# A change to a kernel

A Trainium2 kernel in Tile for eight cores. Each change is traced through the code before it is run; then its result is given, and at the end why.

## The inputs

From the reference program:

~~~python
kernel_name = 'mk_seq_postln_d1_jaxref_r4_2e2900'
~~~

The reference program's inputs, by name, type and shape, before any split over the cores:

~~~text
L0_attn_x: bfloat16 [8, 512, 256]
L0_attn_w_q: bfloat16 [256, 256]
L0_attn_b_q: bfloat16 [256]
L0_attn_w_k: bfloat16 [256, 256]
L0_attn_b_k: bfloat16 [256]
L0_attn_w_v: bfloat16 [256, 256]
L0_attn_b_v: bfloat16 [256]
L0_attn_w_o: bfloat16 [256, 256]
L0_attn_b_o: bfloat16 [256]
L0_ffn_router_w: bfloat16 [7, 256]
L0_ffn_routing_bias: bfloat16 [7]
L0_ffn_sw1: bfloat16 [704, 256]
L0_ffn_sw2: bfloat16 [256, 704]
L0_ffn_sw3: bfloat16 [704, 256]
L0_ffn_ew1: bfloat16 [7, 704, 256]
L0_ffn_ew2: bfloat16 [7, 256, 704]
L0_ffn_ew3: bfloat16 [7, 704, 256]
~~~

## The kernel

This version passes the check below.

~~~python
import math
from contextlib import ExitStack
from concourse import bass, mybir
from concourse.libnrt import PhysicalAddress, get_dma_mask_from_physical, logical_to_physical_core_id
AX = ("core_a", "core_b", "hbm")
F32 = mybir.dt.float32
BF16 = mybir.dt.bfloat16
I32 = mybir.dt.int32
ACT = mybir.ActivationFunctionType
ALU = mybir.AluOpType
X = mybir.AxisListType.X
ET = mybir.EngineType
LSAT = 24 * math.log(2)
GROUPS = [list(range(8))]
def input_shard_spec():
    return {"L0_attn_x": (AX, None, None)}
def kernel(tc, ins, outs):
    nc = tc.nc
    out = outs[0][:]
    ins = {k: v[:] for k, v in ins.items()}
    P = 128
    NE = 7
    x_d = ins["L0_attn_x"]
    with (
        tc.sbuf_pool(name="const", bufs=1) as cp,
        tc.sbuf_pool(name="alias", bufs=1) as ap_,
        tc.sbuf_pool(name="work", bufs=2) as wp,
        tc.sbuf_pool(name="pt", bufs=4) as ptp,
        tc.sbuf_pool(name="ln2", bufs=4) as l2p,
        tc.psum_pool(name="big", bufs=2) as bigp,
        tc.psum_pool(name="one", bufs=4) as onep,
    ):
        def big(dtype=F32):
            return bigp.tile([P, 1024], F32, name="big")
        def one(dtype=F32):
            n = 512 if dtype == F32 else 1024
            return onep.tile([P, n], dtype, name="one")
        xn = cp.tile([P, 4, 256], BF16, name="xn")
        wq = cp.tile([P, 2, 256], BF16, name="wq")
        wk = cp.tile([P, 2, 256], BF16, name="wk")
        wv = cp.tile([P, 2, 256], BF16, name="wv")
        wo = cp.tile([P, 2, 256], BF16, name="wo")
        bqk = cp.tile([P, 4], BF16, name="bqk")
        bvr = cp.tile([1, 256], BF16, name="bvr")
        bob = cp.tile([P, 256], BF16, name="bob")
        rwn = cp.tile([NE, 256], BF16, name="rwn")
        rbb = cp.tile([P, NE], BF16, name="rbb")
        wn1 = cp.tile([88, 8, 256], BF16, name="wn1")
        wn3 = cp.tile([88, 8, 256], BF16, name="wn3")
        wn2 = cp.tile([P, 2, 768], BF16, name="wn2")
        nc.vector.memset(wn2[:, :, 704:768], 0.0)
        nc.sync.dma_start(out=xn[:], in_=x_d[0].rearrange("(t p) c -> p t c", p=P))
        nc.scalar.dma_start(out=wk[:], in_=ins["L0_attn_w_k"].rearrange("(k p) n -> p k n", p=P))
        nc.scalar.dma_start(out=wq[:], in_=ins["L0_attn_w_q"].rearrange("(k p) n -> p k n", p=P))
        nc.scalar.dma_start(out=bqk[:, 0:2], in_=ins["L0_attn_b_q"].rearrange("(m p) -> p m", p=P))
        nc.scalar.dma_start(out=bqk[:, 2:4], in_=ins["L0_attn_b_k"].rearrange("(m p) -> p m", p=P))
        pid = nc.sync.partition_id()
        ex = ((7 - pid) * 7) // 8
        def load_ffn(n1, n3, n2):
            nc.sync.dma_start(out=wn1[:], in_=n1.rearrange("(j p) c -> p j c", p=88))
            nc.sync.dma_start(out=wn3[:], in_=n3.rearrange("(j p) c -> p j c", p=88))
            nc.sync.dma_start(out=wn2[:, :, 0:704], in_=n2.rearrange("(k p) i -> p k i", p=P))
        with tc.If(pid == 7) as cmp:
            load_ffn(ins["L0_ffn_sw1"], ins["L0_ffn_sw3"], ins["L0_ffn_sw2"])
        with cmp.Else():
            load_ffn(*(ins[k][bass.ds(ex, 1)].rearrange("o a b -> (o a) b")
                       for k in ("L0_ffn_ew1", "L0_ffn_ew3", "L0_ffn_ew2")))
        nc.scalar.dma_start(out=wv[:], in_=ins["L0_attn_w_v"].rearrange("(k p) n -> p k n", p=P))
        nc.scalar.dma_start(out=wo[:], in_=ins["L0_attn_w_o"].rearrange("(k p) n -> p k n", p=P))
        es = ExitStack()
        es.enter_context(tc.manual_schedule(engines={ET.PE, ET.Activation, ET.DVE, ET.Pool}))
        wide = cp.tile([P, 512], BF16, name="wide")
        nc.vector.memset(wide[:], 1.0)
        def warm(n):
            ps = one()
            nc.tensor.matmul(ps[:, 0:n], lhsT=wide[:, 0:P], rhs=wide[:, 0:n], start=True, stop=True)
        for _ in range(5):
            warm(512)
        ident = cp.tile([P, P], BF16, name="ident")
        nc.vector.memset(ident[:], 1.0)
        nc.gpsimd.affine_select(out=ident[:], in_=ident[:], pattern=[[1, P]], compare_op=ALU.is_equal,
                                fill=0.0, base=0, channel_multiplier=-1)
        nc.gpsimd.dma_start(out=bvr[:], in_=ins["L0_attn_b_v"].rearrange("(o n) -> o n", o=1))
        nc.gpsimd.dma_start(out=bob[:], in_=ins["L0_attn_b_o"].partition_broadcast(P))
        nc.gpsimd.dma_start(out=rwn[:], in_=ins["L0_ffn_router_w"])
        nc.gpsimd.dma_start(out=rbb[:], in_=ins["L0_ffn_routing_bias"].partition_broadcast(P))
        identf = cp.tile([P, P], F32, name="identf")
        nc.vector.tensor_copy(out=identf[:], in_=ident[:])
        onesf = cp.tile([P, 8], F32, name="onesf")
        nc.vector.memset(onesf[:], 1.0)
        ones = cp.tile([P, P], BF16, name="ones")
        nc.vector.memset(ones[:], 1.0)
        eps = cp.tile([P, 1], F32, name="eps")
        nc.vector.memset(eps[:], 1e-5)
        mhalf = cp.tile([P, 1], F32, name="mhalf")
        nc.vector.memset(mhalf[:], -0.5)
        vaug = cp.tile([P, 4, 16, 17], BF16, name="vaug")
        nc.vector.memset(vaug[:], 1.0)
        ut = cp.tile([P, P], BF16, name="ut")
        nc.gpsimd.affine_select(out=ut[:], in_=ones[:], pattern=[[1, P]], compare_op=ALU.is_gt,
                                fill=0.0, base=0, channel_multiplier=-1)
        mskf = cp.tile([P, 8], F32, name="mskf")
        nc.gpsimd.affine_select(out=mskf[:], in_=onesf[:, 0:8], pattern=[[-16, 8]], compare_op=ALU.is_ge,
                                fill=0.0, base=0, channel_multiplier=1)
        nc.gpsimd.affine_select(out=mskf[:], in_=mskf[:], pattern=[[16, 8]], compare_op=ALU.is_ge,
                                fill=0.0, base=15, channel_multiplier=-1)
        def iota_f(name, shape, pattern, base=0, cm=0):
            t = cp.tile(shape, F32, name=name)
            nc.gpsimd.iota(t[:], pattern=pattern, base=base, channel_multiplier=cm, allow_small_or_imprecise_dtypes=True)
            return t
        rev7 = iota_f("rev7", [P, NE], [[-1, NE]], base=NE)
        iota7k = cp.tile([P, NE], BF16, name="iota7k")
        nc.gpsimd.iota(iota7k[:], pattern=[[1024, NE]], base=0, channel_multiplier=0, allow_small_or_imprecise_dtypes=True)
        ebase = cp.tile([P, 4], F32, name="ebase")
        nc.vector.memset(ebase[:], math.e)
        pslot = iota_f("pslot", [P, NE], [[1024, NE]], cm=1)
        islot = iota_f("islot", [P, NE, P], [[1024, NE], [1, P]])
        bqkf = cp.tile([P, 4], F32, name="bqkf")
        nc.vector.tensor_copy(out=bqkf[:], in_=bqk[:])
        bqm = cp.tile([P, 2], F32, name="bqm")
        nc.vector.tensor_scalar(out=bqm[:], in0=bqkf[:, 0:2], scalar1=0.25, scalar2=None, op0=ALU.mult)
        xT = cp.tile([P, 2, 512], BF16, name="xT")
        for k in range(2):
            ps = one(BF16)
            for t in range(4):
                nc.tensor.transpose(ps[:, t * P:(t + 1) * P], xn[:, t, k * P:(k + 1) * P], ident[:])
            (nc.scalar.copy if k else nc.vector.tensor_copy)(xT[:, k, :], ps[:, 0:512])
        qb = cp.tile([P, 2, 512], BF16, name="qb")
        qh = ap_.tile([P, 16, 512], BF16, name="A")
        kT = cp.tile([P, 2, 512], BF16, name="kT")
        def k_proj(m):
            ps = one()
            for k in range(2):
                nc.tensor.matmul(ps[:], lhsT=wk[:, k, m * P:(m + 1) * P], rhs=xT[:, k, :], start=k == 0, stop=k == 1)
            nc.vector.tensor_scalar(out=kT[:, m, :], in0=ps[:], scalar1=bqkf[:, 2 + m:3 + m], scalar2=None, op0=ALU.add)
        def q_proj(m):
            ps = one()
            for k in range(2):
                nc.tensor.matmul(ps[:], lhsT=wq[:, k, m * P:(m + 1) * P], rhs=xT[:, k, :], start=k == 0, stop=k == 1)
            nc.scalar.activation(qb[:, m, :], ps[:], ACT.Identity, bias=bqm[:, m:m + 1], scale=0.25)
        def q_mask(h0, h1):
            for h in range(h0, h1):
                nc.vector.tensor_scalar(out=qh[:, h, :], in0=qb[:, h // 8, :], scalar1=mskf[:, h % 8:h % 8 + 1], scalar2=None,
                                        op0=ALU.mult)
        def v_proj(t):
            ps = one()
            for k in range(2):
                nc.tensor.matmul(ps[:, 0:256], lhsT=xT[:, k, t * P:(t + 1) * P], rhs=wv[:, k, :], start=k == 0, stop=False)
            nc.tensor.matmul(ps[:, 0:256], lhsT=ones[0:1, :], rhs=bvr[:], start=False, stop=True)
            nc.scalar.copy(vaug[:, t, :, 0:16], ps[:, 0:256].rearrange("p (h d) -> p h d", d=16))
        xb = cp.tile([P, 4, 256], F32, name="xb")
        for t in range(4):
            nc.gpsimd.tensor_tensor(out=xb[:, t, :], in0=xn[:, t, :], in1=bob[:], op=ALU.add)
        rwT = cp.tile([P, 2, 2, NE], BF16, name="rwT")
        rws = cp.tile([NE, 1], F32, name="rws")
        rwc = cp.tile([NE, 256], F32, name="rwc")
        def rw_centre():
            nc.vector.tensor_reduce(out=rws[:], in_=rwn[:], axis=X, op=ALU.add)
            nc.vector.tensor_scalar(out=rws[:], in0=rws[:], scalar1=1.0 / 256, scalar2=None, op0=ALU.mult)
            nc.vector.tensor_scalar(out=rwc[:], in0=rwn[:], scalar1=rws[:], scalar2=None, op0=ALU.subtract)
        def rw_transpose():
            ps = one()
            for k in range(2):
                nc.tensor.transpose(ps[:, k * 8:k * 8 + NE], rwc[:, k * P:(k + 1) * P], identf[0:NE, 0:NE])
            pv = ps[:, 0:16].rearrange("p (k e) -> p k e", k=2)[:, :, 0:NE]
            nc.vector.tensor_copy(out=rwT[:, 0], in_=pv)
            nc.vector.tensor_tensor(out=rwT[:, 1], in0=pv, in1=rwT[:, 0], op=ALU.subtract)
        WN = (1408, 1408, 1536)
        stg = [cp.tile([P, n], BF16, name=f"stg{i}") for i, n in enumerate(WN)]
        wall = [cp.tile([P, 8, n] if i == 2 else [P, 8 * n + 64], BF16, name=f"wall{i}") for i, n in enumerate(WN)]
        wdst = [wall[0][:, 0:8 * 1408].rearrange("p (r f) -> p r f", r=8),
                wall[1][:, 0:8 * 1408].rearrange("p (r f) -> p r f", r=8), wall[2][:]]
        def w13_transpose(g, wn, k):
            ps = one(BF16)
            for j in range(8):
                nc.tensor.transpose(ps[:, j * 88:(j + 1) * 88], wn[:, j, k * P:(k + 1) * P], ident[0:88, 0:88])
            (nc.scalar.copy if k else nc.vector.tensor_copy)(stg[g][:, k * 704:(k + 1) * 704], ps[:, 0:704])
        def w2_transpose(k):
            ps = one(BF16)
            for j in range(6):
                nc.tensor.transpose(ps[:, j * P:(j + 1) * P], wn2[:, k, j * P:(j + 1) * P], ident[:])
            nc.vector.tensor_copy(out=stg[2][:].rearrange("p (j c) -> p j c", j=6)[:, :, k * P:(k + 1) * P],
                                  in_=ps[:, 0:768].rearrange("p (j c) -> p j c", j=6))
        for i in range(2):
            nc.vector.memset(wall[i][:, 8 * 1408:], 0.0)
        ccs = ExitStack()
        cc = ccs.enter_context(tc.collective(replica_groups=GROUPS, shared_outs=wdst, sems=3))
        def send_w(g):
            cc.remote_dma_broadcast_einops(wdst[g], stg[g][:], remote_sem=cc.sems[g], repeat="R p f -> S p R f")
        def wup(e, w, k, j):
            o = (7 - e) * 1408 + k * 704 + j * P
            return wall[w][:, o:o + P]
        def wdn(e, j):
            return wall[2][:, 7 - e, j * 256:(j + 1) * 256]
        x1 = cp.tile([P, 4, 256], F32, name="x1")
        x1b = cp.tile([P, 4, 256], BF16, name="x1b")
        x1T = cp.tile([P, 2, 512], BF16, name="x1T")
        ORDER = (0, 1, 2, 3)
        groups = []
        for si in ORDER:
            nh = 1 if si >= 2 else 2
            for h in range(0, 16, 2 * nh):
                groups.append((si, [list(range(h + b * nh, h + (b + 1) * nh)) for b in range(2)]))
        def scores(g):
            si, banks = g
            n = (si + 1) * P
            nq = len(banks[0])
            nb = n * nq
            sc = big()
            for b in range(2):
                for q, h in enumerate(banks[b]):
                    for ti in range(si + 1):
                        o = b * 512 + q * n + ti * P
                        nc.tensor.matmul(sc[:, o:o + P], lhsT=kT[:, h // 8, ti * P:(ti + 1) * P],
                                         rhs=qh[:, h, si * P:(si + 1) * P], start=True, stop=True)
            pT = ptp.tile([P, 2, 512], BF16, name="pT")
            nc.scalar.activation(pT[:, :, 0:nb], sc[:].rearrange("p (b n) -> p b n", b=2)[:, :, 0:nb], ACT.Exp)
            for q in range(nq):
                d = pT[:, :, q * n + si * P:(q + 1) * n]
                nc.gpsimd.affine_select(out=d, in_=d, pattern=[[0, 2], [1, P]], compare_op=ALU.is_ge, fill=0.0,
                                        base=0, channel_multiplier=-1)
            return pT
        def attn_v(g, pT, av):
            si, banks = g
            n = (si + 1) * P
            for b in range(2):
                for q, h in enumerate(banks[b]):
                    for ti in range(si + 1):
                        nc.tensor.matmul(av[:, h * 17:(h + 1) * 17], lhsT=pT[:, b, q * n + ti * P:q * n + (ti + 1) * P],
                                         rhs=vaug[:, ti, h, :], start=ti == 0, stop=ti == si)
        oh = cp.tile([P, 4, NE], BF16, name="oh")
        lmax = cp.tile([P, 4], F32, name="lmax")
        slot = cp.tile([P, 4], F32, name="slot")
        pf = cp.tile([P, 4, NE * P], BF16, name="pf")
        recs = cp.tile([P, 4, 16], F32, name="recs")
        def one_hot(t):
            nc.vector.tensor_scalar(out=pf[:, t, :], in0=islot[:].rearrange("p e r -> p (e r)"), scalar1=slot[:, t:t + 1],
                                    scalar2=None, op0=ALU.is_equal)
        def tail_steps(si, av):
            st = {}
            def tl(nm, shape, dt=F32):
                st[nm] = wp.tile(shape, dt, name=nm)
                return st[nm]
            def head_norm():
                avv = av[:, 0:272].rearrange("p (h d) -> p h d", d=17)
                rec = recs[:, si, :]
                nc.vector.reciprocal(out=rec, in_=avv[:, :, 16])
                nc.vector.tensor_tensor(out=tl("o", [P, 256], BF16)[:].rearrange("p (h d) -> p h d", d=16), in0=avv[:, :, 0:16],
                                        in1=rec.unsqueeze(2).to_broadcast([P, 16, 16]), op=ALU.mult)
            def o_trans():
                ps = one(BF16)
                for k in range(2):
                    nc.tensor.transpose(ps[:, k * P:(k + 1) * P], st["o"][:, k * P:(k + 1) * P], ident[:])
                nc.vector.tensor_copy(out=tl("oT", [P, 256], BF16)[:], in_=ps[:, 0:256])
            def proj():
                ps = one()
                for k in range(2):
                    nc.tensor.matmul(ps[:, 0:256], lhsT=st["oT"][:, k * P:(k + 1) * P], rhs=wo[:, k, :], start=k == 0, stop=k == 1)
                nc.vector.tensor_tensor(out=tl("r", [P, 256])[:], in0=ps[:, 0:256], in1=xb[:, si, :], op=ALU.add)
            def stats():
                bst, mv = tl("st", [P, 6]), tl("mv", [P, 2])
                nc.vector.bn_stats(out=bst[:], in_=st["r"][:])
                nc.vector.bn_aggr(out=mv[:], in_=bst[:])
                nc.vector.tensor_scalar(out=tl("rs", [P, 1])[:], in0=mv[:, 1:2], scalar1=1e-5, scalar2=None, op0=ALU.add)
            def power():
                nc.gpsimd.tensor_tensor(out=st["rs"][:], in0=st["rs"][:], in1=mhalf[:], op=ALU.pow)
            def r_trans(eng):
                ps = one()
                for k in range(2):
                    nc.tensor.transpose(ps[:, k * P:(k + 1) * P], st["r"][:, k * P:(k + 1) * P], identf[:])
                hi, lo = tl("rTh", [P, 256], BF16), tl("rTl", [P, 256], BF16)
                eng(hi[:], ps[:, 0:256])
                nc.vector.tensor_tensor(out=lo[:], in0=ps[:, 0:256], in1=hi[:], op=ALU.subtract)
            def logits():
                st["lps"] = ps = one()
                terms = [(a, b, k) for k in range(2) for a, b in (("rTh", 0), ("rTh", 1), ("rTl", 0))]
                for i, (a, b, k) in enumerate(terms):
                    nc.tensor.matmul(ps[:, 0:NE], lhsT=st[a][:, k * P:(k + 1) * P], rhs=rwT[:, b, k, :], start=i == 0, stop=i == 5)
            def norm():
                nc.vector.tensor_scalar(out=x1[:, si, :], in0=st["r"][:], scalar1=st["mv"][:, 0:1], scalar2=st["rs"][:],
                                        op0=ALU.subtract, op1=ALU.mult)
            def norm_b(eng):
                eng(x1b[:, si, :], x1[:, si, :])
            def choose():
                lg, key, kmax = tl("lg", [P, NE]), tl("key", [P, NE]), tl("kmax", [P, 1])
                nc.vector.scalar_tensor_tensor(out=lg[:], in0=st["lps"][:, 0:NE], scalar=st["rs"][:], in1=rbb[:],
                                               op0=ALU.mult, op1=ALU.add)
                nc.vector.tensor_scalar(out=lg[:], in0=lg[:], scalar1=-50.0, scalar2=LSAT, op0=ALU.max, op1=ALU.min)
                nc.vector.tensor_reduce(out=lmax[:, si:si + 1], in_=lg[:], axis=X, op=ALU.max)
                nc.vector.scalar_tensor_tensor(out=key[:], in0=lg[:], scalar=lmax[:, si:si + 1], in1=rev7[:],
                                               op0=ALU.is_ge, op1=ALU.mult)
                nc.vector.tensor_reduce(out=kmax[:], in_=key[:], axis=X, op=ALU.max)
                nc.vector.tensor_scalar(out=oh[:, si, :], in0=rev7[:], scalar1=kmax[:], scalar2=None, op0=ALU.is_equal)
            def rank():
                st["rps"] = ps = one()
                nc.tensor.matmul(ps[:, 0:NE], lhsT=ones[0:1, :], rhs=iota7k[0:1, :], start=True, stop=False)
                for t2 in ORDER[:ORDER.index(si)]:
                    nc.tensor.matmul(ps[:, 0:NE], lhsT=ones[:], rhs=oh[:, t2, :], start=False, stop=False)
                nc.tensor.matmul(ps[:, 0:NE], lhsT=ut[:], rhs=oh[:, si, :], start=False, stop=True)
            def dispatch():
                sv = tl("sv", [P, NE])
                nc.vector.tensor_tensor(out=sv[:], in0=st["rps"][:, 0:NE], in1=oh[:, si, :], op=ALU.mult)
                nc.vector.tensor_reduce(out=slot[:, si:si + 1], in_=sv[:], axis=X, op=ALU.add)
                one_hot(si)
            def x_trans(eng):
                ps = one(BF16)
                for k in range(2):
                    nc.tensor.transpose(ps[:, k * P:(k + 1) * P], x1b[:, si, k * P:(k + 1) * P], ident[:])
                eng(x1T[:, :, si * P:(si + 1) * P], ps[:, 0:256].rearrange("p (k t) -> p k t", k=2))
            return dict(head_norm=head_norm, o_trans=o_trans, proj=proj, stats=stats, power=power, r_trans=r_trans,
                        logits=logits, norm=norm, norm_b=norm_b, choose=choose, rank=rank, dispatch=dispatch, x_trans=x_trans)
        vcopy = nc.vector.tensor_copy
        scopy = nc.scalar.copy
        gsh = cp.tile([P, 6, 512], BF16, name="gsh")
        def shared_up(j, c0, c1):
            n = c1 - c0
            hp = [one(), one()]
            sg = [wp.tile([P, 512], BF16, name=f"sg{w}") for w in range(2)]
            for w in range(2):
                for k in range(2):
                    nc.tensor.matmul(hp[w][:, 0:n], lhsT=wup(0, w, k, j), rhs=x1T[:, k, c0:c1], start=k == 0, stop=k == 1)
                nc.scalar.activation(sg[w][:, 0:n], hp[w][:, 0:n], ACT.Silu if w == 0 else ACT.Copy)
            def mult():
                nc.vector.tensor_tensor(out=gsh[:, j, c0:c1], in0=sg[0][:, 0:n], in1=sg[1][:, 0:n], op=ALU.mult)
            return mult
        def shared_up2(j):
            hp = one()
            for w in range(2):
                for k in range(2):
                    nc.tensor.matmul(hp[:, w * 256:(w + 1) * 256], lhsT=wup(0, w, k, j), rhs=x1T[:, k, 0:256], start=k == 0, stop=k == 1)
            th = wp.tile([P, 256], F32, name="th")
            nc.scalar.activation(th[:], hp[:, 0:256], ACT.Tanh, scale=0.5)
            nc.vector.scalar_tensor_tensor(out=th[:], in0=th[:], scalar=1.0, in1=hp[:, 0:256], op0=ALU.add, op1=ALU.mult)
            nc.vector.scalar_tensor_tensor(out=gsh[:, j, 0:256], in0=th[:], scalar=0.5, in1=hp[:, 256:512],
                                           op0=ALU.mult, op1=ALU.mult)
        warm(512)
        warm(512)
        k_proj(0)
        q_proj(0)
        for _ in range(3):
            warm(512)
        wt = [lambda g=g, wn=wn, k=k: w13_transpose(g, wn, k) for g, wn in ((0, wn1), (1, wn3)) for k in range(2)]
        vp = [lambda t=t: v_proj(t) for t in range(4)]
        q_mask(0, 4)
        slots = [[lambda: k_proj(1), lambda: q_proj(1), lambda: q_mask(4, 8), vp[0]],
                 [lambda: q_mask(8, 12), wt[0], wt[1], lambda: send_w(0)],
                 [lambda: q_mask(12, 16), vp[1], wt[2], wt[3], lambda: send_w(1)],
                 [vp[2], vp[3], rw_centre],
                 [lambda: w2_transpose(0), lambda: w2_transpose(1), lambda: send_w(2)],
                 [rw_transpose]]
        LAG = 2
        pend, tails, avs = {}, [], {}
        for i in range(len(groups) + LAG):
            for w, f in tails:
                if w == i - 0.5:
                    f()
            if i < len(groups):
                pend[i] = scores(groups[i])
            tails = [(w, f) for w, f in tails if w != i - 0.5]
            due = [f for w, f in tails if w <= i]
            tails = [(w, f) for w, f in tails if w > i]
            for f in due:
                f()
            for f in slots[i] if i < len(slots) else ():
                f()
            if i == 8:
                for g in range(3):
                    cc.wait_inc(cc.sems[g], 16, acquire=[wdst[g]])
                ccs.close()
            if 17 <= i < 23:
                shared_up2(i - 17)
            if i >= LAG:
                g = groups[i - LAG]
                si = g[0]
                if si not in avs:
                    avs[si] = one()
                attn_v(g, pend.pop(i - LAG), avs[si])
                if i - LAG + 1 == len(groups) or groups[i - LAG + 1][0] != si:
                    T = tail_steps(si, avs[si])
                    T["head_norm"]()
                    if si < 3:
                        tails += [(i + 1, T["o_trans"]), (i + 2, T["proj"]), (i + 2, T["stats"]), (i + 2.5, T["power"]),
                                  (i + 3, lambda T=T: T["r_trans"](vcopy)), (i + 4, T["norm"]),
                                  (i + 4, lambda T=T: T["norm_b"](vcopy)), (i + 5, T["logits"]), (i + 6, lambda T=T: T["x_trans"](vcopy)),
                                  (i + 6, T["choose"]), (i + 7, T["rank"]), (i + 7, T["dispatch"])]
        for w, f in tails:
            f()
        xsp = [big(), big()]
        def gather(t, xsp=xsp):
            for k in range(2):
                for h0, h1 in ((0, 512), (512, 896)):
                    nc.tensor.matmul(xsp[k][:, h0:h1], lhsT=x1b[:, t, k * P:(k + 1) * P], rhs=pf[:, t, h0:h1],
                                     start=t == 0, stop=t == 3)
        c4 = {nm: cp.tile([P, 4], F32, name=nm) for nm in ("pc", "tw", "ca", "cb", "mone")}
        nc.vector.memset(c4["mone"][:], -1.0)
        def weights(t0, t1):
            pc, tw, ca, cb, mone = (c4[nm][:, t0:t1] for nm in ("pc", "tw", "ca", "cb", "mone"))
            e = nc.gpsimd
            e.tensor_scalar(out=pc, in0=lmax[:, t0:t1], scalar1=-1.0, scalar2=None, op0=ALU.mult)
            e.tensor_tensor(out=pc, in0=ebase[:, t0:t1], in1=pc, op=ALU.pow)
            e.tensor_scalar(out=pc, in0=pc, scalar1=1.0, scalar2=None, op0=ALU.add)
            e.tensor_tensor(out=pc, in0=pc, in1=mone, op=ALU.pow)
            e.tensor_scalar(out=pc, in0=pc, scalar1=1e-8, scalar2=1.0 - 1e-8, op0=ALU.max, op1=ALU.min)
            e.tensor_scalar(out=tw, in0=pc, scalar1=0.5, scalar2=1e-8, op0=ALU.add, op1=ALU.add)
            e.tensor_scalar(out=tw, in0=tw, scalar1=0.5, scalar2=2.0, op0=ALU.max, op1=ALU.min)
            e.tensor_tensor(out=tw, in0=tw, in1=mone, op=ALU.pow)
            e.tensor_scalar(out=ca, in0=tw, scalar1=0.5, scalar2=None, op0=ALU.mult)
            e.tensor_tensor(out=cb, in0=tw, in1=pc, op=ALU.mult)
        ca, cb = c4["ca"], c4["cb"]
        sh = cp.tile([P, 4, 256], F32, name="sh")
        def shared_down(t):
            ps = one()
            for j in range(6):
                nc.tensor.matmul(ps[:, 0:256], lhsT=gsh[:, j, t * P:(t + 1) * P], rhs=wdn(0, j), start=j == 0, stop=j == 5)
            def fin_down():
                nc.vector.scalar_tensor_tensor(out=sh[:, t, :], in0=ps[:, 0:256], scalar=ca[:, t:t + 1], in1=x1[:, t, :],
                                               op0=ALU.mult, op1=ALU.add)
            return fin_down
        gather(0)
        T["o_trans"]()
        gather(1)
        T["proj"]()
        T["stats"]()
        T["power"]()
        T["r_trans"](scopy)
        mu = [shared_up(0, 256, 384)]
        T["logits"]()
        T["norm"]()
        T["choose"]()
        T["norm_b"](nc.gpsimd.tensor_copy)
        mu += [shared_up(1, 256, 384)]
        gather(2)
        T["rank"]()
        T["dispatch"]()
        weights(0, 4)
        T["x_trans"](scopy)
        mu += [shared_up(2, 256, 384)]
        fd = shared_down(0)
        gather(3)
        xs = cp.tile([P, 2, NE * P], BF16, name="xs")
        for c0, c1 in ((0, 256), (256, 896)):
            nc.vector.tensor_copy(out=xs[:, 0, c0:c1], in_=xsp[0][:, c0:c1])
            nc.scalar.copy(xs[:, 1, c0:c1], xsp[1][:, c0:c1])
        for m in mu:
            m()
        fd()
        for j in range(3, 6):
            shared_up(j, 256, 384)()
        shared_down(1)()
        sbc = cp.tile([P, 512], F32, name="sbc")
        pb = cp.tile([P, NE, 512], BF16, name="pb")
        def combine_matrix():
            ps = one()
            for t in range(4):
                nc.tensor.matmul(ps[:, t * P:(t + 1) * P], lhsT=slot[:, t:t + 1].to_broadcast([P, P]), rhs=identf[:],
                                 start=True, stop=True)
            nc.vector.tensor_copy(out=sbc[:], in_=ps[:])
            for e in range(NE):
                nc.gpsimd.tensor_scalar(out=pb[:, e, :], in0=sbc[:], scalar1=pslot[:, e:e + 1], scalar2=None, op0=ALU.is_equal)
        combine_matrix()
        okr = cp.tile([P, 64], BF16, name="okr")
        fl = cp.tile([1, 72], F32, name="fl")
        fli = cp.tile([1, 1], I32, name="fli")
        rv = recs[:].rearrange("p t h -> p (t h)")
        nc.vector.tensor_scalar(out=okr[:], in0=rv, scalar1=math.exp(40), scalar2=None, op0=ALU.is_le)
        nc.vector.scalar_tensor_tensor(out=okr[:], in0=rv, scalar=math.exp(-80), in1=okr[:], op0=ALU.is_ge, op1=ALU.mult)
        ps = one()
        nc.tensor.matmul(ps[0:1, 0:64], lhsT=ones[:, 0:1], rhs=okr[:], start=True, stop=True)
        for t in range(4):
            nc.tensor.matmul(ps[0:1, 64:64 + NE], lhsT=ones[:, 0:1], rhs=oh[:, t, :], start=t == 0, stop=t == 3)
        nc.vector.tensor_scalar(out=fl[:, 0:64], in0=ps[0:1, 0:64], scalar1=127.5, scalar2=None, op0=ALU.is_lt)
        nc.vector.tensor_scalar(out=fl[:, 64:64 + NE], in0=ps[0:1, 64:64 + NE], scalar1=128.5, scalar2=None, op0=ALU.is_le)
        nc.vector.tensor_reduce(out=fli[:], in_=fl[:, 0:64 + NE], axis=X, op=ALU.min)
        ys = cp.tile([P, NE, 256], BF16, name="ys")
        def routed_up(e):
            g = wp.tile([P, 6, P], BF16, name="g")
            for half in range(2):
                hp = big()
                for jj in range(3):
                    j = half * 3 + jj
                    for w in range(2):
                        for k in range(2):
                            nc.tensor.matmul(hp[:, w * 512 + jj * P:w * 512 + (jj + 1) * P], lhsT=wup(e + 1, w, k, j),
                                             rhs=xs[:, k, e * P:(e + 1) * P], start=k == 0, stop=k == 1)
                s = wp.tile([P, 384], BF16, name="s")
                nc.scalar.activation(s[:], hp[:, 0:384], ACT.Silu)
                nc.vector.tensor_tensor(out=g[:, half * 3:half * 3 + 3, :].rearrange("p j t -> p (j t)"),
                                        in0=s[:], in1=hp[:, 512:896], op=ALU.mult)
            return g
        def routed_down(e, g):
            ps = one()
            for j in range(6):
                nc.tensor.matmul(ps[:, 0:256], lhsT=g[:, j, :], rhs=wdn(e + 1, j), start=j == 0, stop=j == 5)
            nc.scalar.copy(ys[:, e, :], ps[:, 0:256])
        def redo(g_live):
            for si in range(4):
                n = (si + 1) * P
                av = one()
                for h in range(16):
                    sc, m = one(), wp.tile([P, 1], F32, name="m")
                    qm = wp.tile([P, P], BF16, name="qm")
                    nc.vector.tensor_scalar(out=qm[:], in0=qb[:, h // 8, si * P:n], scalar1=mskf[:, h % 8:h % 8 + 1], scalar2=None, op0=ALU.mult)
                    nc.tensor.matmul(sc[:, 0:n], lhsT=qm[:], rhs=kT[:, h // 8, 0:n], start=True, stop=True)
                    nc.vector.tensor_copy(out=sbc[:, 0:n], in_=sc[:, 0:n])
                    d = sbc[:, si * P:n]
                    nc.gpsimd.affine_select(out=d, in_=d, pattern=[[-1, P]], compare_op=ALU.is_ge, fill=-3e38, base=0,
                                            channel_multiplier=1)
                    nc.vector.tensor_reduce(out=m[:], in_=sbc[:, 0:n], axis=X, op=ALU.max)
                    nc.vector.tensor_scalar(out=m[:], in0=m[:], scalar1=-1.0, scalar2=None, op0=ALU.mult)
                    pp = ptp.tile([P, 2, 512], BF16, name="pT")
                    nc.scalar.activation(pp[:, 0, 0:n], sbc[:, 0:n], ACT.Exp, bias=m[:])
                    pt = one(BF16)
                    for ti in range(si + 1):
                        nc.tensor.transpose(pt[:, ti * P:(ti + 1) * P], pp[:, 0, ti * P:(ti + 1) * P], ident[:])
                    nc.vector.tensor_copy(out=pp[:, 1, 0:n], in_=pt[:, 0:n])
                    for ti in range(si + 1):
                        nc.tensor.matmul(av[:, h * 17:(h + 1) * 17], lhsT=pp[:, 1, ti * P:(ti + 1) * P], rhs=vaug[:, ti, h, :],
                                         start=ti == 0, stop=ti == si)
                S = tail_steps(si, av)
                for f in ("head_norm", "o_trans", "proj", "stats", "power"):
                    S[f]()
                S["r_trans"](vcopy)
                S["logits"]()
                S["norm"]()
                S["norm_b"](vcopy)
                S["x_trans"](vcopy)
                for f in ("choose", "rank", "dispatch"):
                    S[f]()
            weights(0, 4)
            for j in range(6):
                shared_up(j, 0, 512)()
            for t in range(4):
                shared_down(t)()
            for k in range(4):
                if k:
                    nc.vector.tensor_scalar(out=slot[:], in0=slot[:], scalar1=-128.0, scalar2=None, op0=ALU.add)
                    for t in range(4):
                        one_hot(t)
                xp = [big(), big()]
                for t in range(4):
                    gather(t, xp)
                for q in range(2):
                    nc.vector.tensor_copy(out=xs[:, q, :], in_=xp[q][:, 0:NE * P])
                combine_matrix()
                for e in range(NE):
                    routed_down(e, routed_up(e))
                for t in range(4):
                    ps = one()
                    for e in range(NE):
                        nc.tensor.matmul(ps[:, 0:256], lhsT=pb[:, e, t * P:(t + 1) * P], rhs=ys[:, e, :], start=e == 0, stop=e == NE - 1)
                    nc.vector.scalar_tensor_tensor(out=sh[:, t, :], in0=ps[:, 0:256], scalar=cb[:, t:t + 1], in1=sh[:, t, :],
                                                   op0=ALU.mult, op1=ALU.add)
            for z in (xs, ys, cb, g_live):
                nc.vector.memset(z[:], 0.0)
        every = ap_.tile([P, 8192], BF16, name="A")[:].rearrange("p (t r c) -> p t r c", t=4, r=8)
        fin = cp.tile([P, 4, 256], BF16, name="fin")
        of = out.rearrange("b (t p) c -> p t b c", p=P)
        def routed(e, gp):
            g = routed_up(e)
            if e < 3:
                for j in (2 * e, 2 * e + 1):
                    shared_up(j, 384, 512)()
            elif e < 5:
                shared_down(e - 1)()
            if gp is not None:
                routed_down(e - 1, gp)
            return g
        gp = None
        for e in range(6):
            gp = routed(e, gp)
        ok = nc.values_load(fli[0:1, 0:1], min_val=0, max_val=1)
        with tc.collective(replica_groups=GROUPS, shared_outs=[every], sems=5) as co:
            def send(t):
                for arm in tc.SwitchCoreId([ET.Pool], n=256):
                    rank = arm.logical % 8
                    if rank == 0:
                        if t == 0:
                            co.wait_entry_barrier(synchronizes=[])
                        co.wait_inc(co.sems[t], 7 * 8, acquire=[every[:, t]])
                        continue
                    src = arm.pa.phys
                    dst = logical_to_physical_core_id(arm.logical - rank, arm.node_id_4 & 1, trn_type="TRN2")
                    mask = get_dma_mask_from_physical(src, dst)
                    engs = [b for b in range(16) if mask >> b & 1]
                    pa = PhysicalAddress.from_phys(dst)
                    co.remote_dma(every[:, t, rank, :], fin[:, t, :], remote_sem=co.sems[t], local_sem=co.sems[4], pid=pa.pnc, routing_id=pa.rid,
                                  dma_engine_mask=sum(1 << b for b in engs[:8]))
                    if t == 3:
                        co.wait_inc(co.sems[4], 32, acquire_for_writing=[fin[:]], block_collective=True)
            def rest(gp):
                routed_down(NE - 1, routed(6, gp))
                vs = []
                for t in range(4):
                    ps = one()
                    for e in range(NE):
                        nc.tensor.matmul(ps[:, 0:256], lhsT=pb[:, e, t * P:(t + 1) * P], rhs=ys[:, e, :], start=e == 0, stop=e == NE - 1)
                    v = {nm: l2p.tile([P, n], F32, name=nm + "2") for nm, n in (("r2", 256), ("st", 6), ("mv", 2), ("rs", 2))}
                    vs.append(v)
                    nc.vector.scalar_tensor_tensor(out=v["r2"][:], in0=ps[:, 0:256], scalar=cb[:, t:t + 1], in1=sh[:, t, :],
                                                   op0=ALU.mult, op1=ALU.add)
                    if t:
                        scale(t - 1, vs[t - 1])
                    nc.vector.bn_stats(out=v["st"][:], in_=v["r2"][:])
                    if t:
                        shift(t - 1, vs[t - 1])
                    nc.vector.bn_aggr(out=v["mv"][:], in_=v["st"][:])
                    nc.scalar.activation(v["rs"][:, 0:1], v["mv"][:, 1:2], ACT.Sqrt, bias=eps[:])
                scale(3, vs[3])
                shift(3, vs[3])
                with tc.If(pid == 0):
                    for t in range(4):
                        nc.sync.dma_start(out=of[:, t, 0], in_=fin[:, t, :])
                        nc.sync.dma_start(out=of[:, t, 1:8], in_=every[:, t, 1:8, :])
            def scale(t, v):
                nc.vector.reciprocal(out=v["rs"][:, 0:1], in_=v["rs"][:, 0:1])
            def shift(t, v):
                nc.vector.tensor_scalar(out=v["rs"][:, 1:2], in0=v["mv"][:, 0:1], scalar1=v["rs"][:, 0:1], scalar2=-1.0,
                                        op0=ALU.mult, op1=ALU.mult)
                nc.scalar.activation(fin[:, t, :], v["r2"][:], ACT.Identity, bias=v["rs"][:, 1:2], scale=v["rs"][:, 0:1])
                send(t)
            with tc.If(ok == 1, preferred_fallthrough_block=True) as arm:
                rest(gp)
            with arm.Else():
                redo(gp)
                rest(gp)
        es.close()
~~~

## The check

Each version is built for the chip and then run in the instruction-level simulator with its race detector on. The run must end, and the outputs must be finite and agree with the reference within bounds. A version can fail by a data race, a semaphore race, a deadlock, NaN or inf, wrong values, a read of memory that it has not written, or a refusal by the build. The simulator fills memory that was never written with NaN and refuses most reads of bytes that still belong to an earlier tile. Tile gives a tile its slot at its first write; tiles of one tag take their slots in the order in which the code first writes them, while other ready work may be reordered; a deadlock over slots is found when the kernel is built.

## Change 1, to the kernel above

~~~diff
--- before.py
+++ after.py
@@ -460,7 +460,7 @@
         combine_matrix()
         okr = cp.tile([P, 64], BF16, name="okr")
         fl = cp.tile([1, 72], F32, name="fl")
-        fli = cp.tile([1, 1], I32, name="fli")
+        fli = cp.tile([1, 3], I32, name="fli")
         rv = recs[:].rearrange("p t h -> p (t h)")
         nc.vector.tensor_scalar(out=okr[:], in0=rv, scalar1=math.exp(40), scalar2=None, op0=ALU.is_le)
         nc.vector.scalar_tensor_tensor(out=okr[:], in0=rv, scalar=math.exp(-80), in1=okr[:], op0=ALU.is_ge, op1=ALU.mult)
@@ -470,10 +470,17 @@
             nc.tensor.matmul(ps[0:1, 64:64 + NE], lhsT=ones[:, 0:1], rhs=oh[:, t, :], start=t == 0, stop=t == 3)
         nc.vector.tensor_scalar(out=fl[:, 0:64], in0=ps[0:1, 0:64], scalar1=127.5, scalar2=None, op0=ALU.is_lt)
         nc.vector.tensor_scalar(out=fl[:, 64:64 + NE], in0=ps[0:1, 64:64 + NE], scalar1=128.5, scalar2=None, op0=ALU.is_le)
-        nc.vector.tensor_reduce(out=fli[:], in_=fl[:, 0:64 + NE], axis=X, op=ALU.min)
+        nc.vector.tensor_reduce(out=fli[:, 0:1], in_=fl[:, 0:64 + NE], axis=X, op=ALU.min)
+        nc.vector.tensor_reduce(out=fli[:, 1:2], in_=fl[:, 0:64], axis=X, op=ALU.min)
+        rnd = cp.tile([1, 4], F32, name="rnd")
+        nc.vector.tensor_reduce(out=rnd[:, 0:1], in_=ps[0:1, 64:64 + NE], axis=X, op=ALU.max)
+        nc.vector.tensor_scalar(out=rnd[:, 1:2], in0=rnd[:, 0:1], scalar1=128.5, scalar2=1.0, op0=ALU.is_ge, op1=ALU.add)
+        for lim in (256.5, 384.5):
+            nc.vector.scalar_tensor_tensor(out=rnd[:, 1:2], in0=rnd[:, 0:1], scalar=lim, in1=rnd[:, 1:2], op0=ALU.is_ge, op1=ALU.add)
+        nc.vector.tensor_copy(out=fli[:, 2:3], in_=rnd[:, 1:2])
         ys = cp.tile([P, NE, 256], BF16, name="ys")
-        def routed_up(e):
-            g = wp.tile([P, 6, P], BF16, name="g")
+        def routed_up(e, tag="g"):
+            g = wp.tile([P, 6, P], BF16, name=tag)
             for half in range(2):
                 hp = big()
                 for jj in range(3):
@@ -492,7 +499,7 @@
             for j in range(6):
                 nc.tensor.matmul(ps[:, 0:256], lhsT=g[:, j, :], rhs=wdn(e + 1, j), start=j == 0, stop=j == 5)
             nc.scalar.copy(ys[:, e, :], ps[:, 0:256])
-        def redo(g_live):
+        def true_max_attention():
             for si in range(4):
                 n = (si + 1) * P
                 av = one()
@@ -531,27 +538,32 @@
                 shared_up(j, 0, 512)()
             for t in range(4):
                 shared_down(t)()
-            for k in range(4):
-                if k:
-                    nc.vector.tensor_scalar(out=slot[:], in0=slot[:], scalar1=-128.0, scalar2=None, op0=ALU.add)
-                    for t in range(4):
-                        one_hot(t)
+        def redo():
+            sm_ok = nc.values_load(fli[0:1, 1:2], min_val=0, max_val=1)
+            rounds = nc.values_load(fli[0:1, 2:3], min_val=1, max_val=4)
+            with tc.If(sm_ok == 0):
+                true_max_attention()
+            with tc.For_i(0, rounds):
                 xp = [big(), big()]
                 for t in range(4):
+                    one_hot(t)
                     gather(t, xp)
                 for q in range(2):
                     nc.vector.tensor_copy(out=xs[:, q, :], in_=xp[q][:, 0:NE * P])
                 combine_matrix()
                 for e in range(NE):
-                    routed_down(e, routed_up(e))
+                    routed_down(e, routed_up(e, "gl"))
                 for t in range(4):
                     ps = one()
                     for e in range(NE):
                         nc.tensor.matmul(ps[:, 0:256], lhsT=pb[:, e, t * P:(t + 1) * P], rhs=ys[:, e, :], start=e == 0, stop=e == NE - 1)
                     nc.vector.scalar_tensor_tensor(out=sh[:, t, :], in0=ps[:, 0:256], scalar=cb[:, t:t + 1], in1=sh[:, t, :],
                                                    op0=ALU.mult, op1=ALU.add)
-            for z in (xs, ys, cb, g_live):
+                nc.vector.tensor_scalar(out=slot[:], in0=slot[:], scalar1=-128.0, scalar2=None, op0=ALU.add)
+            g = wp.tile([P, 6, P], BF16, name="g")
+            for z in (xs, ys, cb, g):
                 nc.vector.memset(z[:], 0.0)
+            return g
         every = ap_.tile([P, 8192], BF16, name="A")[:].rearrange("p (t r c) -> p t r c", t=4, r=8)
         fin = cp.tile([P, 4, 256], BF16, name="fin")
         of = out.rearrange("b (t p) c -> p t b c", p=P)
@@ -621,6 +633,5 @@
             with tc.If(ok == 1, preferred_fallthrough_block=True) as arm:
                 rest(gp)
             with arm.Else():
-                redo(gp)
-                rest(gp)
+                rest(redo())
         es.close()
~~~

### Trace

1. The hunks, in order.
   - `fli` grows from [1, 1] to [1, 3] I32.
   - `fli[:, 0:1]` keeps the old minimum. `fli[:, 1:2]` takes the minimum over the 64 softmax flags. New tile `rnd` [1, 4] F32 computes a round count into `fli[:, 2:3]`.
   - `routed_up` takes a tag; new tag `"gl"` in `wp` (bufs=2).
   - The attention part of `redo` becomes `true_max_attention`, run under `tc.If(sm_ok == 0)`.
   - Four unrolled rounds become `tc.For_i(0, rounds)`. `slot` is lowered at the end of a trip, and `one_hot` runs in every trip.
   - `redo` no longer touches the old live `gp`. It makes a new tile of tag `"g"`, clears it and returns it; the Else arm calls `rest(redo())`.

2. Flags. `ps[0:1, 64:71]` holds expert counts, written by the four `oh` matmuls before the reads. For max 100 the count is 0+1 = 1; for 129 it is 2; for 257, 3; for 385, 4; for 512, 4. This equals ceil(max/128). The VectorE reads have one PSUM input, at partition 0, and the copy from fp32 to int32 is exact. `rnd[:, 1:2]` as both `in1` and `out` is a one-element in-place update. Each column is written before `values_load`.

3. Loop arithmetic. Slot is 1024e + rank. Trip 1 matches ranks 0..127, then `scalar1=-128.0` moves ranks 128..255 into place. Earlier ranks land in 1024e-128..1024e-1, which is 896..1023 of the previous expert and is never in `islot`. With two rounds, trip 2 finishes; with four, trip 4 covers ranks 384..511. `sh` accumulates across trips. Closed.

4. Is `sh` complete when attention is skipped? Main code runs `fd()` for t=0 and `shared_down(1)()`. Then `elif e < 5: shared_down(e - 1)()` covers t=2 at e=3 and t=3 at e=4, and gsh columns 384..511 are filled at e=0..2. All precede the branch, and `ca` and `cb` come from `weights(0, 4)`. Closed.

5. Is `rounds` valid after `true_max_attention`? That function rewrites `oh` and `slot`, while `fli[0:1, 2:3]` was formed from the earlier `oh`. If softmax was bad and the corrected routing is fuller, too few trips run and tokens lose their expert. This is a real narrowing, since four trips always ran before. It needs inputs whose corrected routing is fuller; the printed lines do not show `setup_float32`, so it stays conditional.

6. Space. The growth is `rnd` (32 bytes padded) and `gl` 2 × 1536 = 3072. Bytes per partition, each tile padded to 32, in `cp`:
   - inputs and weights through `wn2`: 19008;
   - `wide` through `bqm`: 8384, subtotal 27392;
   - `xT`, `qb`, `kT` 6144 and `xb` 4096: 37632;
   - router tiles 1120: 38752;
   - `stg` 8704 and `wall` 69888: 117344;
   - `x1`, `x1b`, `x1T` 8192; `oh`, `lmax`, `slot` 128; `pf` 7168; `recs` 256: 133088;
   - `gsh` 6144, `c4` 160, `sh` 4096, `xs` 3584, `sbc` 2048, `pb` 7168: 156288;
   - `okr`, `fl`, `fli`, `rnd` 480, `ys` 3584, `fin` 2048: 162400.

   `ap_` adds 16384; `wp` adds 2 × 10496 = 20992; `ptp` 8192; `l2p` 4480. The total is 212448. The Trainium skill's SBUF page gives 224 KiB less 16 KiB of descriptor scratch, 212992. It fits with 544 bytes left, provided nothing else is reserved.

7. PSUM. `big` has 2 slots of 2 banks, `one` 4 of 1: eight banks as before. In a trip, `xp` takes both `big` slots and is read by the two copies into `xs` before `routed_up` asks for another. `combine_matrix` and `routed_down` each use one `one` tile and evacuate it. No held tile crosses the back edge. Closed.

8. Tag `"gl"`: seven tiles per trip over two slots, each read by `routed_down(e, ...)` directly after it is made. At e=2 the slot of e=0 has had its last reader. Closed.

9. Tag `"g"`, two slots. Main code makes tiles for e=0..5, and `routed_down(e - 1, gp)` releases each one trip later. After e=5, g4 has had its last read (in trip 5) and g5 is `gp`, still unread. So one slot is free and one is held by g5.

10. If arm: `rest(gp)` calls `routed(6, gp)`. `routed_up(6)` fills the free slot, then `routed_down(5, gp)` reads g5, then `routed_down(6, ...)` reads g6. Two slots suffice.

11. Else arm before the change: `redo(gp)` cycled its tiles through the one free slot, cleared `gp` itself, and `rest(gp)` made one more. At most two tiles were live, with g5 one of them and read in this arm.

12. Else arm after the change: `g = wp.tile([P, 6, P], BF16, name="g")` takes its slot at the memset, which is the free one. Then `rest` runs `routed_up(6)`, which makes another tile; in `routed`, `g = routed_up(e)` stands above `routed_down(e - 1, gp)`. So two new tiles are made in this arm. Who frees g5 in this arm?

13. No line of the Else arm reads or writes g5. Its only remaining reader is the If arm's `routed_down`. A tile's release depends on all its accessors, and an If/Else is scheduled as a unit. A tile made before the branch can then be released safely only when the branch is done, because a release inside the If arm never runs on the Else path. On that reading, three tiles (g5, the cleared `g`, the e=6 tile) want two slots. The e=6 tile waits for a release behind the branch containing it, or for `g`, whose reader stands after `routed_up(6)`'s matmuls on PE. If that closes a cycle, it is found at build, whatever the inputs.

14. Could g5 be freed on entry to the Else arm? Only a builder that tracks liveness per arm would do that; no printed line settles it. If it does, the slots suffice and the arm is sound apart from step 5.

15. Remaining places. The zeros in `xs`, `ys`, `cb` and `g` make `rest` return `sh`, as before. `For_i` carries a full barrier on its back edge, which orders the rewrites of `pf`, `slot` and `xs` between trips. `send` is not in the loop, so no collective increment repeats.

16. Weighing. The first fault met is the slot count of tag `"g"` in the Else arm, at build and independent of data, resting on g5's release standing behind the branch. Next is the stale `rounds`, which needs a failed softmax flag. The space margin is thin but positive. The forecast is a deadlock over slots, with a pass remaining possible if the dead tile is freed per arm.

Verdict before the run: it deadlocks (chance of passing: 42 in 100).

### Result

The version passed the check.

## Why change 1 passed

A near version deadlocked:

~~~text
concourse.bass_interp.DeadlockException: Deadlock detected!
Tile g_4701 (needed by I-4652, BassTileLoopBlock from kernel.py::546) is waiting for a slot of tag 'g' (without tag= or offset=, a tile's tag is its name) of pool 'work' (bufs=2); only 1 of that tag's slots is held (by g_1525), but this control-flow block can't start until as many are free as its body uses.
If the tiles on a line above must be live at the same time, raise bufs= for their tag or give some of them another tag.
Core 0, ins I-5025, InstMemset from kernel.py::564 deadlocked waiting for instruction I-4723, InstMatmult from kernel.py::490 to complete in instruction I-5025
[cut]
~~~

From that version to this one:

~~~diff
--- before.py
+++ after.py
@@ -480,6 +480,6 @@
         nc.vector.tensor_copy(out=fli[:, 2:3], in_=rnd[:, 1:2])
         ys = cp.tile([P, NE, 256], BF16, name="ys")
-        def routed_up(e):
-            g = wp.tile([P, 6, P], BF16, name="g")
+        def routed_up(e, tag="g"):
+            g = wp.tile([P, 6, P], BF16, name=tag)
             for half in range(2):
                 hp = big()
@@ -539,5 +539,5 @@
             for t in range(4):
                 shared_down(t)()
-        def redo(g_live):
+        def redo():
             sm_ok = nc.values_load(fli[0:1, 1:2], min_val=0, max_val=1)
             rounds = nc.values_load(fli[0:1, 2:3], min_val=1, max_val=4)
@@ -553,5 +553,5 @@
                 combine_matrix()
                 for e in range(NE):
-                    routed_down(e, routed_up(e))
+                    routed_down(e, routed_up(e, "gl"))
                 for t in range(4):
                     ps = one()
@@ -561,6 +561,8 @@
                                                    op0=ALU.mult, op1=ALU.add)
                 nc.vector.tensor_scalar(out=slot[:], in0=slot[:], scalar1=-128.0, scalar2=None, op0=ALU.add)
-            for z in (xs, ys, cb, g_live):
+            g = wp.tile([P, 6, P], BF16, name="g")
+            for z in (xs, ys, cb, g):
                 nc.vector.memset(z[:], 0.0)
+            return g
         every = ap_.tile([P, 8192], BF16, name="A")[:].rearrange("p (t r c) -> p t r c", t=4, r=8)
         fin = cp.tile([P, 4, 256], BF16, name="fin")
@@ -632,5 +634,4 @@
                 rest(gp)
             with arm.Else():
-                redo(gp)
-                rest(gp)
+                rest(redo())
         es.close()
~~~

The riskiest place is the two-slot tag `"g"` around the new runtime loop. `with tc.For_i(0, rounds):` is a control-flow block, and the near version's message states the rule: the block "can't start until as many are free as its body uses". There `routed_down(e, routed_up(e))` put tag `g` inside the loop, so the body wanted both slots. One was held by `g_1525`, likely the live `gp`, which `nc.vector.memset(z[:], 0.0)` over `g_live` and then `rest(gp)` still had to access after the loop. The memset stands behind the loop and the loop behind the slot, so the build finds a cycle.

`routed_down(e, routed_up(e, "gl"))` gives the loop two slots of its own that nothing outside holds. With `g = wp.tile([P, 6, P], BF16, name="g")` and `return g`, the Else arm stops using the old tile altogether. It makes two `g` tiles: the cleared tile and the one from `routed_up(6)`, which precedes `routed_down(e - 1, gp)`. The pass shows that both obtained a slot. By what mechanism is not printed.

The older unrolled rounds had no loop block and took `g` slots one tile at a time.

On a chip. No chip run of this version is shown, and a pass in the simulator leaves that open.

The trace in hindsight. Step 13 feared a cycle over tag `"g"`, but the e=6 tile is first written on VectorE, and PE's read of the cleared `g` does not wait for that write. Step 16 still forecast the cycle. The new `g`, returned by `redo()` and passed to `rest`, replaces `gp` on that path, so no Else line needs the old bytes.

Step 8 closed `"gl"` trip by trip and never asked what a loop block needs free at entry, which is the rule the message states. Step 11 is sound for the unrolled version.

Step 5's stale `rounds` is in the passing version: `true_max_attention` rewrites `oh` after `fli[:, 2:3]` is formed. A run with bad softmax flags and fuller corrected routing is not shown here. Step 6's total stands only as an estimate; the pass confirms that the space was enough.

To carry over. When unrolled work moves into a Tile loop, count per tag the slots its body uses against tiles held across the loop. For a tile live into a branch, check every arm: if one of them accesses that tile, count its slot as held in all of them.
